# Spiking-trace attention, causal token mixing and a gated MLP over eight steps

A Trainium2 kernel in raw Bass, and a series of changes to it. Each change is traced through the code, then its result is given.

The kernel first updates the spike traces and the attention state in chunks: gpsimd and DVE form the products, PE transposes them and ACT evacuates PSUM. The attention is projected to tokens, normalised and turned into q, k, v and feature tiles of 128 tokens, whose gram blocks go through `comp` to the DRAM scratch `comp_d`. SP reads the blocks back into `cc` one half at a time, and `solve_setup`, `solve_rows` and `solve_end` turn them into causal mixing weights, with gpsimd building `gn` from `cc`, `rsum` and `bk`. The weights pass through `w_d` to the back phase, which mixes values, adds the residual, normalises, applies the MLP and stores `out`. Each engine runs its own instruction stream, and semaphore counts, some of them given starting credits by SP, order one stream against another.

## The inputs

The reference program's inputs, by name, type and shape:

~~~text
x: int32 [8, 256]
fside_BSS_pre_trace: float32 [8, 256, 256]
fside_BSS_post_trace: float32 [8, 256, 256]
fside_BSS_attention: float32 [8, 256, 256]
L0_tok_latent_pre_weight: float32 [1, 256, 256]
L0_tok_latent_post_weight: float32 [1, 256, 256]
L0_tok_latent_pre_tau_s: float32 [1, 256, 256]
L0_tok_latent_post_tau_s: float32 [1, 256, 256]
L0_tok_v_w: float32 [128, 256]
L0_tok_v_b: float32 [128]
L0_attn_W_qkvb: float32 [1544, 128]
L0_attn_W_o: float32 [128, 512]
L0_attn_ln_g: float32 [128]
L0_attn_ln_b: float32 [128]
L0_ffn_and_w1: float32 [160, 160]
L0_ffn_and_b1: float32 [160]
L0_ffn_and_w2: float32 [160, 160]
L0_ffn_and_b2: float32 [160]
L0_ffn_or_w1: float32 [160, 160]
L0_ffn_or_b1: float32 [160]
L0_ffn_or_w2: float32 [160, 160]
L0_ffn_or_b2: float32 [160]
L0_ffn_xor_w1: float32 [160, 160]
L0_ffn_xor_b1: float32 [160]
L0_ffn_xor_w2: float32 [160, 160]
L0_ffn_xor_b2: float32 [160]
~~~

## The kernel

This version passes the check below. Parts that the changes do not touch are left out, as marked.

~~~python
from contextlib import ExitStack
import numpy as np
import concourse.bass as bass
from concourse import mybir
F32 = mybir.dt.float32
I32 = mybir.dt.int32
ALU = mybir.AluOpType
ACT = mybir.ActivationFunctionType
AX_X = mybir.AxisListType.X
P = 128
STEPS = 8
NEUR = 256
E = 128
HEADS, DH = 8, 64
NT = STEPS * NEUR // P
NPT = P // STEPS
HALVES = NEUR // P
SB = 2
CH = STEPS // SB
FEAT = 2 * 2 * DH
XW = 2 * DH + 2
QW = 4
NQ = P // 32
COMP = 2 * HEADS * STEPS + 3 * HEADS
OFF_SUM, OFF_BETA = 2 * HEADS * STEPS, 2 * HEADS * STEPS + 2 * HEADS
GE = 160
HID = 3 * GE
GIN = 8
DT = 0.001
EPS = 1e-5
ROUND = 12582912.0
C_ID, C_M16, C_M4, C_CAUS, C_RAMP, C_IOTA, C_STRI = 0, 128, 144, 148, 212, 276, 292
C_ALL = 356
PAIRS = NT // 2
ROWS_AHEAD = 4
GROUPS = NT // 4
TWO_PAIRS = 31
def av(t, off, *dims, parts=P, p0=0):
    a = t[:]
    step = a.ap[0][0]
    return bass.AP(a.tensor, a.offset + p0 * step + off, [[step, parts]] + [list(d) for d in dims])
def build(nc, spk_rows, spk_cols, pre, post, att, wpre, wpost, tpre, tpost, vwT, vb, wqkvT, woT, lng, lnb,
          w1, w2, b2, consts, out):
    ctx = ExitStack()
    with ctx:
        def sb(name, shape, dt=F32):
            return ctx.enter_context(nc.sbuf_tensor(name, shape, dt))
        def sem(name):
            return ctx.enter_context(nc.semaphore(name))
        cst = sb("cst", [P, C_ALL])
        X = sb("X", [P, 2, 2 * HEADS * XW])
        spk_i = X[:, 0, 0:STEPS * NEUR].bitcast(I32)
        vst = sb("vst", [P, NT * HEADS * DH])
        attT = vst[:, 0:2 * NEUR * STEPS]
        spk_f = vst[:, 2 * NEUR * STEPS:3 * NEUR * STEPS]
        spk_m = vst[:, 3 * NEUR * STEPS:4 * NEUR * STEPS]
        col_i = sb("col_i", [P, HALVES * STEPS], I32)
        col_f = sb("col_f", [P, HALVES * STEPS])
        col_m = sb("col_m", [P, HALVES * STEPS])
        lat = sb("lat", [P, 4, HALVES * NEUR])
        F = sb("F", [P, 2, 2 * HEADS * FEAT])
        FT = sb("FT", [P, HEADS, 2, 2, P])
# ... lines 63 to 85 left out
        xs = sb("xs", [P, 2, P])
        comp = sb("comp", [P, 2, COMP])
        gmask = sb("gmask", [P, 2 * HEADS * 32])
        cc = sb("cc", [P, STEPS * COMP])
        rsum = sb("rsum", [P, STEPS, 2 * HEADS])
        beta = sb("beta", [P, STEPS, HEADS])
        bk = sb("bk", [P, STEPS, HEADS])
        gn = sb("gn", [P, STEPS * HEADS * STEPS])
        an = sb("an", [P, STEPS * HEADS * STEPS])
        inv = sb("inv", [P, STEPS * HEADS * STEPS])
        prod = sb("prod", [P, 2, HEADS * STEPS * STEPS])
        nn = sb("nn", [P, STEPS * HEADS * STEPS])
        den = sb("den", [P, STEPS * HEADS])
        wc = sb("wc", [P, STEPS * HEADS * STEPS])
        wt = sb("wt", [P, 2, 2, HEADS * STEPS])
# ... lines 101 to 113 left out
        U = sb("U", [P, 2, 2, GIN])
        UT = sb("UT", [GIN, 2, 2, P])
# ... lines 116 to 125 left out
        comp_d = nc.dram_tensor("comp_scratch", (NT * P, COMP), F32, kind="Internal").ap()
        w_d = nc.dram_tensor("w_scratch", (NT * P, HEADS * STEPS), F32, kind="Internal").ap()
        pqk = ctx.enter_context(nc.psum_tensor("pqk", [P, 1024], F32))
        pv = ctx.enter_context(nc.psum_tensor("pv", [P, 512], F32))
        ptr = ctx.enter_context(nc.psum_tensor("ptr", [P, 2, 512], F32))
        pgr = ctx.enter_context(nc.psum_tensor("pgr", [P, 2, 512], F32))
        pms = ctx.enter_context(nc.psum_tensor("pms", [P, 512], F32))
        ident = cst[:, C_ID:C_ID + P]
        pback = [pms, pv]
        phid = [pqk[:], pgr[:].rearrange("p u n -> p (u n)")]
        s_cst, s_tau, s_wgt, s_spk, s_w = (sem(n) for n in (
            "consts_in", "taus_in", "latent_weights_in", "spikes_in", "weights_in"))
        s_trace = [sem(f"trace_in{k}") for k in range(CH)]
        s_exp = sem("latent_exp_done")
        s_lat = sem("latents_ready")
        s_dve = sem("vector_step")
        s_prod, s_pre, s_dpost = sem("pool_products"), sem("pre_trace_ready"), sem("post_trace_decayed")
        s_anew, s_atr, s_aev = sem("attention_new"), sem("attention_transposed"), sem("attention_evacuated")
        s_hmm, s_hev, s_htr, s_htok = sem("h_product"), sem("h_evacuated"), sem("h_transposed"), sem("h_in_tokens")
        s_var, s_rstd, s_hb = sem("variance_ready"), sem("rstd_ready"), sem("h_plus_bias_ready")
        s_x, s_xtr, s_xT = sem("x_ready"), sem("x_transposed"), sem("xT_ready")
        s_xs, s_qk, s_v = sem("x_staged"), sem("qk_product"), sem("v_product")
        s_bev = sem("beta_evacuated")
        s_relu, s_vev = sem("relu_done"), sem("v_evacuated")
        s_f, s_ftr, s_fev = sem("features_ready"), sem("features_transposed"), sem("features_evacuated")
        s_gram, s_comp = sem("gram_ready"), sem("blocks_ready")
        s_cout = [sem("blocks_stored0"), sem("blocks_stored1")]
        s_cused = sem("blocks_read")
        s_scale, s_gstep, s_gn = sem("solve_scales_ready"), sem("pool_solve_step"), sem("gn_ready")
        s_cin, s_wc, s_wout = sem("blocks_loaded"), sem("mix_weights_solved"), sem("mix_weights_stored")
        s_bload = [sem("back_tiles_loaded0"), sem("back_tiles_loaded1")]
        s_wexp = sem("mix_weights_expanded")
        s_oT, s_oTs, s_y, s_xa = sem("out_product"), sem("out_evacuated"), sem("wo_product"), sem("residual_added")
        s_bvar, s_brstd = sem("back_variance"), sem("back_rstd")
        s_u, s_ut, s_uts = sem("mlp_in_ready"), sem("mlp_in_transposed"), sem("mlp_in_evacuated")
        s_hid, s_mlp = sem("hidden_ready"), sem("hidden_used")
        s_res, s_out = sem("result_ready"), sem("result_stored")
        s_settled = sem("wait_carried")
        block = ctx.enter_context(nc.Block())
        def settled(eng):
            eng.sem_inc(s_settled, 1)
        @block.sync
        def _(sp):
            for credit_of, n in ((s_anew, 4), (s_atr, 2), (s_aev, 2), (s_v, 2),
# ... lines 170 to 172 left out
                                 (s_uts, 2), (s_mlp, 2)):
                sp.sem_inc(credit_of, n)
            sp.dma_start(lat[:, 2, :], tpre.rearrange("(f p) j -> p f j", p=P)).then_inc(s_tau, 16)
            sp.dma_start(lat[:, 3, :], tpost.rearrange("(f p) j -> p f j", p=P)).then_inc(s_tau, 16)
            sp.dma_start(lat[:, 0, :], wpre.rearrange("(f p) j -> p f j", p=P)).then_inc(s_wgt, 16)
            sp.dma_start(lat[:, 1, :], wpost.rearrange("(f p) j -> p f j", p=P)).then_inc(s_wgt, 16)
            with sp.Fori(0, HALVES) as hf:
                for k in range(CH):
                    sp.wait_ge(s_anew, hf * CH + k + 1)
                    settled(sp)
                    for n, src in enumerate((pre, post, att)):
                        sp.dma_start(trace[k][n].rearrange("p (b j) -> p b j", b=SB),
                                     src[SB * k:SB * k + SB, bass.ds(hf * P, P), :].rearrange("b p j -> p b j")
                                     ).then_inc(s_trace[k], 16)
            def store_blocks(t, u):
                sp.wait_ge(s_comp, t + (1 + 2))
                settled(sp)
                sp.wait_ge(s_vev, t + (1 + 1))
                settled(sp)
                sp.dma_start(comp_d[bass.ds(t * P, P), :], comp[:, u, :]).then_inc(s_cout[u], 16)
            def by_neuron(dram, hf):
                return dram[hf * (NT * P // 2):(hf + 1) * (NT * P // 2), :].rearrange("(p s) c -> p (s c)", s=STEPS)
            for hf in range(HALVES):
                with sp.Fori(0, NT // 4) as m:
                    for u in range(2):
                        store_blocks(m * 2 + (hf * (NT // 2) + u), u)
                for u in range(2):
                    sp.wait_ge(s_cout[u], hf * 64 + (64 + 16))
                if hf:
                    sp.wait_ge(s_cused, hf)
                sp.dma_start(cc[:], by_neuron(comp_d, hf)).then_inc(s_cin, 16)
            def store_mix_weights(hf):
                sp.wait_ge(s_wc, hf + 1)
                sp.dma_start(by_neuron(w_d, hf), wc[:]).then_inc(s_wout, 16)
                sp.wait_ge(s_wout, 16 * (hf + 1))
            def load(p, w):
                sp.wait_ge(s_wexp, p * 2 + 1)
                settled(sp)
                sp.wait_ge(s_oT, p * 2 + 1)
                settled(sp)
                for u in range(2):
                    sp.dma_start(wt[:, w, u, :], w_d[bass.ds((p * 2 + u) * P, P), :]).then_inc(s_bload[w], 16)
                    sp.dma_start(vs[:, w, u, :], av(vst, (p * 2 + u) * 512, [1, 512])).then_inc(s_bload[w], 16)
            def store(b):
                sp.wait_ge(s_res, b + 1)
                for t in range(4 * b, 4 * b + 4):
                    sp.dma_start(out[:, t * NPT:(t + 1) * NPT, :].rearrange("t i e -> i t e"),
                                 z_all[:, t * E:(t + 1) * E]).then_inc(s_out, 16)
            sp.wait_ge(s_f, 32 + 16 * NT)
            sp.wait_ge(s_ftr, 16 + 8 * NT)
            store_mix_weights(0)
            for p in range(PAIRS):
                if p == PAIRS // 2:
                    store_mix_weights(1)
                load(p, p % 2)
                if p % 2 and p > 4:
                    store((p - 5) // 2)
            for b in range((PAIRS - 4) // 2, PAIRS // 2):
                store(b)
            sp.wait_ge(s_out, 16 * NT)
        @block.gpsimd
        def _(pool):
            pool.dma_start(spk_i, spk_rows.partition_broadcast(P)).then_inc(s_spk, 16)
            pool.dma_start(col_i[:], spk_cols.rearrange("(f p) b -> p f b", p=P)).then_inc(s_spk, 16)
            pool.dma_start(cst[:], consts).then_inc(s_cst, 16)
            pool.wait_ge(s_lat, 1)
            with pool.Fori(0, HALVES) as hf:
                for k in range(CH):
                    u = k % 2
                    c = hf * CH + k
                    pool.wait_ge(s_trace[k], hf * 48 + 48)
                    pool.wait_ge(s_anew, c + 3)
                    settled(pool)
                    nc.gpsimd.tensor_tensor(dec_post[u].rearrange("p (b j) -> p b j", b=SB),
                                            trace[k][1].rearrange("p (b j) -> p b j", b=SB),
                                            av(lat, hf * NEUR + 3 * 512, [0, SB], [1, NEUR]),
                                            ALU.mult).then_inc(s_dpost, 1)
                    nc.gpsimd.tensor_tensor(new_pre[u].rearrange("p (b j) -> p b j", b=SB),
                                            trace[k][0].rearrange("p (b j) -> p b j", b=SB),
                                            av(lat, hf * NEUR + 2 * 512, [0, SB], [1, NEUR]), ALU.mult)
                    nc.gpsimd.tensor_tensor(inc_pre[u].rearrange("p (b j) -> p b j", b=SB),
                                            av(spk_f, SB * k * NEUR, [NEUR, SB], [1, NEUR]),
                                            av(lat, hf * NEUR, [0, SB], [1, NEUR]), ALU.mult).then_inc(s_prod, 1)
                    pool.wait_ge(s_prod, c + 1)
                    nc.gpsimd.tensor_tensor(new_pre[u], new_pre[u], inc_pre[u], ALU.add).then_inc(s_pre, 1)
            pool.wait_ge(s_w, 16 * 9)
            with pool.Fori(0, 2) as m:
                g0 = m * 2
                for u in range(2):
                    pool.wait_ge(s_var, g0 + (u + 1))
                    nc.gpsimd.tensor_tensor(rstd[:, u, :], veps[:, u, :], mhalf[:], ALU.pow).then_inc(s_rstd, 1)
                    nc.gpsimd.tensor_tensor(av(hb_tok, (g0 + u) * 512, [E, 4], [1, E]),
                                            h_st[:, u, :].rearrange("p (t e) -> p t e", e=E),
                                            av(bet, 0, [0, 4], [1, E]), ALU.add).then_inc(s_hb, 1)
            for hf in range(HALVES):
                pool.wait_ge(s_scale, hf + 1)
                gv = gn[:].rearrange("p (t h s) -> p t h s", t=STEPS, h=HEADS)
                factors = (av(rsum, 0, [0, STEPS], [2, HEADS], [2 * HEADS, STEPS]),
                           av(bk, 0, [HEADS, STEPS], [1, HEADS], [0, STEPS]),
                           av(cst, C_STRI, [STEPS, STEPS], [0, HEADS], [1, STEPS]))
                for n, factor in enumerate(factors):
                    nc.gpsimd.tensor_tensor(gv, gv if n else av(cc, 0, [1, STEPS], [16, HEADS], [COMP, STEPS]), factor,
                                            ALU.mult).then_inc(s_gstep, 1)
                    pool.wait_ge(s_gstep, 3 * hf + n + 1)
                nc.gpsimd.memset(av(gn, 0, [65, STEPS], [8, HEADS]), -1.0).then_inc(s_gn, 1)
            def expand(p, w, u):
                if u == 0:
                    pool.wait_ge(s_bload[w], (p - w) * 32 + 64)
                    pool.wait_ge(s_oT, p * 2 + 1)
                nc.gpsimd.tensor_tensor(wexp[:, w, u].rearrange("p h (i t) -> p h i t", t=STEPS),
                                        av(wt, (2 * w + u) * 64, [STEPS, HEADS], [0, NPT], [1, STEPS]),
                                        av(cst, C_M16, [0, HEADS], [1, NPT], [0, STEPS]),
                                        ALU.mult).then_inc(s_wexp, 1)
            def power(p, n):
                pool.wait_ge(s_bvar, p * 2 + (n + 1))
                nc.gpsimd.tensor_tensor(rstd[:, n, 0:2], veps[:, n, 0:2], mhalf[:, 0:2], ALU.pow).then_inc(s_brstd, 1)
            for p in range(2):
                expand(p, p, 0)
                expand(p, p, 1)
            with pool.Fori(0, PAIRS // 2 - 1) as m:
                for w in range(2):
                    p = m * 2 + w
                    power(p, 0)
                    power(p, 1)
                    expand(p + 2, w, 0)
                    expand(p + 2, w, 1)
            for p in range(PAIRS - 2, PAIRS):
                power(p, 0)
                power(p, 1)
        @block.scalar
        def _(act):
            act.wait_ge(s_tau, 32)
            nc.scalar.activation(lat[:, 2:4, :], lat[:, 2:4, :], ACT.Exp, scale=-1.0).then_inc(s_exp, 1)
            act.wait_ge(s_exp, 1)
            nc.scalar.activation(lat[:, 2:4, :], lat[:, 2:4, :], ACT.Exp, scale=-DT).then_inc(s_exp, 1)
            act.wait_ge(s_wgt, 32)
            nc.scalar.activation(lat[:, 0:2, :], lat[:, 0:2, :], ACT.Exp).then_inc(s_exp, 1)
            act.dma_start(vw[:], vwT.rearrange("(c p) e -> p c e", p=P)).then_inc(s_w, 16)
            act.dma_start(vbias[:], vb).then_inc(s_w, 16)
            act.dma_start(wqkv[:], wqkvT).then_inc(s_w, 16)
            act.dma_start(wo[:], woT.rearrange("(c p) e -> p c e", p=P)).then_inc(s_w, 16)
            act.dma_start(gam[:], lng.partition_broadcast(P)).then_inc(s_w, 16)
            act.dma_start(bet[:], lnb.partition_broadcast(P)).then_inc(s_w, 16)
            act.dma_start(w1s[:], w1.rearrange("r k n -> k r n")).then_inc(s_w, 16)
            act.dma_start(w2s[:], w2.partition_broadcast(P)).then_inc(s_w, 16)
            act.dma_start(b2s[:], b2.partition_broadcast(P)).then_inc(s_w, 16)
            def evacuate_attention(c):
                hf, k = divmod(c, CH)
                act.wait_ge(s_atr, c + (1 + 2))
                for b in range(SB):
                    last = nc.scalar.activation(
                        av(attT, hf * (P * STEPS) + SB * k + b, [NEUR * STEPS, 2], [STEPS, P]),
                        ptr[:, c % 2, b * NEUR:(b + 1) * NEUR].rearrange("p (c i) -> p c i", c=2), ACT.Copy)
                last.then_inc(s_aev, 1)
            def evacuate_h(g):
                act.wait_ge(s_hmm, g + 1)
                if g >= 2:
                    act.wait_ge(s_htr, g - 1)
                nc.scalar.activation(hT[:, g % 2, :], pgr[:, g % 2, :], ACT.Identity,
                                     bias=vbias[:]).then_inc(s_hev, 1)
            def keep_x(g):
                act.wait_ge(s_x, g + 1)
                nc.scalar.activation(av(x_tok, g * 512, [1, 512]), x_st[:, g % 2, :], ACT.Copy)
                act.wait_ge(s_xtr, g + 1)
                nc.scalar.activation(av(xT, g * 512, [1, 512]), pms[:], ACT.Copy).then_inc(s_xT, 1)
                act.wait_ge(s_xT, g + 1)
            def stage(t, u):
                act.wait_ge(s_v, t + 1)
                nc.scalar.activation(xs[:, u, :], av(xT, t * P, [1, P]), ACT.Copy).then_inc(s_xs, 1)
            def evacuate_qkv(t, u):
# ... lines 343 to 346 left out
                for first, sign in ((2, 1.0), (2 + DH, -1.0)):
                    for js in (slice(0, HEADS), slice(HEADS, 2 * HEADS)):
                        nc.scalar.activation(xv[:, js, first:first + DH], qk[:, js], ACT.Relu, scale=sign)
                        yield
                nc.scalar.activation(xv[:, :, 0:2], qk[:, :, DH - 2:DH], ACT.Relu, scale=-1.0).then_inc(s_relu, 1)
                yield
                act.wait_ge(s_v, t + (1 + 2))
                act.wait_ge(s_cout[u], (t - u) * 8 + 16)
                nc.scalar.activation(comp[:, u, OFF_BETA:COMP], pms[:, 0:HEADS], ACT.Exp,
                                     scale=-1.0).then_inc(s_bev, 1)
                yield
                nc.scalar.activation(av(vst, t * 512, [1, 512]), pv[:], ACT.Copy).then_inc(s_vev, 1)
                yield
            def evacuate_features(t, between=iter(()), heads=range(HEADS)):
                for h in heads:
                    act.wait_ge(s_ftr, t * 8 + (16 + h + 1))
                    nc.scalar.activation(FT[:, h].rearrange("p r q t -> p (r q t)"), ptr[:, h % 2, :],
                                         ACT.Copy).then_inc(s_fev, 1)
                    next(between, None)
            def some(steps, n):
                for _ in range(n):
                    next(steps)
# ... lines 369 to 406 left out
            def evacuate_out(p, w):
                for u in range(2):
                    act.wait_ge(s_oT, p * 2 + (u + 1 + 3))
                    act.wait_ge(s_y, p * 2 + 1)
                    nc.scalar.activation(oT[:, w, u].rearrange("p c t -> p (c t)"), ptr[:, u, :],
                                         ACT.Copy).then_inc(s_oTs, 1)
            def evacuate_mlp_in(p, w):
                act.wait_ge(s_ut, p + (1 + 2))
                act.wait_ge(s_hid, p * 2 + 1)
                nc.scalar.activation(UT[:, w].rearrange("k u t -> k (u t)"), pback[w][0:GIN, 2 * P:4 * P],
                                     ACT.Copy).then_inc(s_uts, 1)
# ... lines 418 to 426 left out
        def _(dve):
            count = [0, 0]
            def step(ins):
                ins.then_inc(s_dve, 1)
                count[1] += 1
                return count[0] + count[1]
            def link(ins, meanwhile=iter(())):
                done = step(ins)
                next(meanwhile, None)
                dve.wait_ge(s_dve, done)
            nc.vector.memset(mhalf[:], -0.5)
            nc.vector.memset(U[:], 1.0)
            dve.wait_ge(s_spk, 32)
            nc.vector.tensor_copy(spk_f, spk_i)
            nc.vector.tensor_scalar(spk_m, spk_i, 0.0, None, ALU.not_equal)
            nc.vector.tensor_copy(col_f[:], col_i[:])
            nc.vector.tensor_scalar(col_m[:], col_i[:], 0.0, None, ALU.not_equal)
            dve.wait_ge(s_exp, 3)
            link(nc.vector.tensor_scalar(lat[:, 0:2, :], lat[:, 0:2, :], DT, None, ALU.mult))
            nc.vector.memset(rstd[:], 0.0).then_inc(s_lat, 1)
            def form_attention(c):
                hf, k = divmod(c, CH)
                u = c % 2
                def halves(out_, in0, col, in1, in0_fixed=None, op=ALU.add):
                    for b in range(SB):
                        js = slice(b * NEUR, (b + 1) * NEUR)
                        last = nc.vector.scalar_tensor_tensor(
                            out_[:, js], in0_fixed if in0_fixed is not None else in0[:, js],
                            av(col, hf * STEPS + SB * k + b, [1, 1]), in1[:, js], ALU.mult, op)
                    return last
                dve.wait_ge(s_dpost, c + 1)
                link(halves(new_post, None, col_f, dec_post[u], av(lat, hf * NEUR + 512, [1, NEUR])))
                link(nc.vector.tensor_tensor(mix, new_post, spk_m[:, SB * k * NEUR:SB * (k + 1) * NEUR], ALU.mult))
                dve.wait_ge(s_pre, c + 1)
# ... lines 461 to 466 left out
            def h_statistics(g):
# ... lines 468 to 478 left out
                link(last)
                nc.vector.tensor_scalar(veps[:, u, :], mv[:, u, :, 1], EPS, None, ALU.add).then_inc(s_var, 1)
            def h_normalise(g):
                u = g % 2
                dve.wait_ge(s_rstd, g + 1)
                if g >= 2:
                    dve.wait_ge(s_xT, g - 1)
                for t in range(4):
                    last = nc.vector.tensor_scalar(x_st[:, u, t * E:(t + 1) * E], h_st[:, u, t * E:(t + 1) * E],
                                                   mv[:, u, t, 0:1], rstd[:, u, t:t + 1], ALU.subtract, ALU.mult)
                last.then_inc(s_x, 1)
# ... lines 490 to 496 left out
            def features(t, u, js=range(2 * HEADS)):
                dve.wait_ge(s_relu, t + (1 + 1))
                dve.wait_ge(s_ftr, t * 8 + 8)
                dve.wait_ge(s_cout[u], (t - u) * 8 + 16)
                for j in js:
                    base = u * 2 * HEADS * XW + j * XW
                    nc.vector.scalar_tensor_tensor(
                        F[:, u, j * FEAT:(j + 1) * FEAT].rearrange("p (r d) -> p r d", r=2),
                        av(X, base + 2, [0, 2], [1, 2 * DH]), 1.0, av(X, base, [1, 2], [1, 2 * DH]),
                        ALU.mult, ALU.mult,
                        accum_out=comp[:, u, OFF_SUM + j:OFF_SUM + j + 1]).then_inc(s_f, 1)
            def blocks(t, u):
                dve.wait_ge(s_comp, t + 2)
                dve.wait_ge(s_gram, t + 1)
                link(nc.vector.tensor_tensor(gmask[:].rearrange("p (j i t) -> p j i t", i=QW, t=STEPS),
                                             pgr[:, u, :].rearrange("p (j i t) -> p j i t", i=QW, t=STEPS),
                                             av(cst, C_M4, [0, 2 * HEADS], [1, QW], [0, STEPS]), ALU.mult))
                nc.vector.tensor_reduce(comp[:, u, 0:OFF_SUM].rearrange("p (j t) -> p j t", t=STEPS),
                                        av(gmask, 0, [32, 2 * HEADS], [1, STEPS], [STEPS, QW]), AX_X,
                                        ALU.add).then_inc(s_comp, 1)
            T3 = STEPS * HEADS
            def solve_setup(hf):
                if hf:
                    dve.wait_ge(s_wc, hf)
                nc.vector.memset(nn[:], 0.0)
                link(nc.vector.memset(inv[:], 0.0))
                nc.vector.memset(av(inv, 0, [65, STEPS], [8, HEADS]), 1.0)
                dve.wait_ge(s_cin, hf * 16 + 16)
                ccv = cc[:].rearrange("p (s c) -> p s c", c=COMP)
                nc.vector.reciprocal(rsum[:], ccv[:, :, OFF_SUM:OFF_BETA])
                link(nc.vector.tensor_scalar(beta[:], ccv[:, :, OFF_BETA:COMP], 1.0, None, ALU.add))
                rk = av(rsum, 0, [0, STEPS], [2, HEADS], [2 * HEADS, STEPS])
                an_v = an[:].rearrange("p (t h s) -> p t h s", t=STEPS, h=HEADS)
                link(nc.vector.reciprocal(beta[:], beta[:]))
                nc.vector.tensor_tensor(bk[:], beta[:], av(rsum, 0, [2 * HEADS, STEPS], [2, HEADS]),
                                        ALU.mult).then_inc(s_scale, 1)
                link(nc.vector.tensor_tensor(an_v, av(cc, 8, [1, STEPS], [16, HEADS], [COMP, STEPS]), rk, ALU.mult))
                link(nc.vector.tensor_tensor(an_v, an_v, av(rsum, 1, [2 * HEADS, STEPS], [2, HEADS], [0, STEPS]),
                                             ALU.mult))
                link(nc.vector.tensor_tensor(an_v, an_v, av(cst, C_CAUS, [STEPS, STEPS], [0, HEADS], [1, STEPS]),
                                             ALU.mult))
                link(nc.vector.tensor_reduce(den[:], an[:].rearrange("p (a s) -> p a s", s=STEPS), AX_X, ALU.add))
                link(nc.vector.tensor_scalar(den[:], den[:], EPS, None, ALU.add))
                link(nc.vector.reciprocal(den[:], den[:]))
                link(nc.vector.tensor_scalar(den[:], den[:], float(DH) ** -0.5, None, ALU.mult))
                dve.wait_ge(s_gn, hf + 1)
                dve.sem_inc(s_cused, 1)
            def products(b, coef, t, n):
                return nc.vector.tensor_tensor(av(prod, b * 512, [n * n, HEADS], [n, n], [1, n]),
                                               av(inv, 0, [8, HEADS], [1, n], [T3, n]),
                                               av(coef, t * T3, [8, HEADS], [0, n], [1, n]), ALU.mult)
            def row(dst, b, t, n, negate):
                return nc.vector.tensor_reduce(av(dst, t * T3, [8, HEADS], [1, n]),
                                               av(prod, b * 512, [n * n, HEADS], [n, n], [1, n]), AX_X, ALU.add,
                                               negate=negate)
            def solve_rows(t, n):
                products(0, gn, t, n)
                link(products(1, an, t - 1, n))
                row(inv, 0, t, n, True)
                link(row(nn, 1, t - 1, n, False))
            def solve_end(hf):
                if hf:
                    dve.wait_ge(s_wout, 16 * hf)
                link(products(1, an, STEPS - 1, STEPS))
                link(row(nn, 1, STEPS - 1, STEPS, False))
                link(nc.vector.tensor_tensor(nn[:].rearrange("p (a u) -> p a u", u=STEPS),
                                             nn[:].rearrange("p (a u) -> p a u", u=STEPS),
                                             av(den, 0, [1, STEPS * HEADS], [0, STEPS]), ALU.mult))
                nc.vector.tensor_tensor(wc[:].rearrange("p (u h t) -> p u h t", u=STEPS, h=HEADS),
                                        av(nn, 0, [1, STEPS], [8, HEADS], [T3, STEPS]),
                                        av(beta, 0, [HEADS, STEPS], [1, HEADS], [0, STEPS]),
                                        ALU.mult).then_inc(s_wc, 1)
            def looped(passes, links):
                assert count[1] - before == links, count[1] - before
                count[:] = [0, before + passes * links]
            HT = NT // 2
            dve.wait_ge(s_atr, 2 + CH * HALVES)
            features(0, 0, range(HEADS))
            h_normalise(1)
# ... lines 576 to 608 left out
            def w2v(t):
                return t.rearrange("p (u e) -> p u e", u=2)
            def stats(src, n, meanwhile=iter(())):
                for u in range(2):
                    last = nc.vector.bn_stats(stat[:, u, :], src[:, u * E:(u + 1) * E])
                link(last, meanwhile)
                settled(dve)
                for u in range(2):
                    last = nc.vector.bn_aggr(mv[:, n, u, :], stat[:, u, :])
                link(last)
                nc.vector.tensor_scalar(veps[:, n, 0:2], mv[:, n, 0:2, 1], EPS, None, ALU.add).then_inc(s_bvar, 1)
            def second_layer(p):
                dve.wait_ge(s_mlp, p * 2 + 2)
# ... lines 622 to 632 left out
            def some(steps, n):
                for _ in range(n):
                    next(steps, None)
            def two_norms(p, w, mlp):
                dve.wait_ge(s_y, p * 2 + (2 + 3))
                nc.vector.tensor_tensor(xa[:], av(x_tok, p * 2 * E, [1, 2 * E]), pback[w][:, 0:2 * E],
                                        ALU.add).then_inc(s_xa, 1)
                dve.wait_ge(s_xa, p + (1 + 2))
                stats(xa, 0)
# ... lines 642 to 648 left out
                for u in range(2):
                    last = nc.vector.scalar_tensor_tensor(av(h2_all, p * 2 * E + u * E, [1, E]),
                                                          xn[:, u * E:(u + 1) * E], rstd[:, 0, u:u + 1],
                                                          av(hb_tok, p * 2 * E + u * E, [1, E]), ALU.mult, ALU.add)
                link(last, mlp)
                settled(dve)
# ... lines 655 to 662 left out
                link(nc.vector.scalar_tensor_tensor(w2v(bits[:]), av(z_all, p * 2 * E + 16, [E, 2], [1, 64]), 0.5,
                                                    av(cst, C_RAMP, [0, 2], [1, 64]), ALU.is_gt, ALU.mult), mlp)
                link(nc.vector.tensor_reduce(top[:], bits[:].rearrange("p (n b) -> p n b", b=16), AX_X, ALU.max), mlp)
                rest = step(nc.vector.tensor_scalar(rem[:], top[:], -1.0, 16.0, ALU.mult, ALU.add))
                dve.wait_ge(s_ut, p + 1)
                nc.vector.tensor_copy(U[:, w, :, 4:7], av(z_all, p * 2 * E + 1, [E, 2], [1, 3]))
# ... lines 669 to 674 left out
            def finish(b):
                zb = b * 4 * E
                link(nc.vector.tensor_scalar(opm[:], av(z_all, zb + 1, [E, 4], [1, 3]), 0.5, None, ALU.is_gt))
                nc.vector.tensor_reduce(anyop[:], opm[:], AX_X, ALU.max)
                nc.vector.tensor_scalar(act2[:], av(z_all, zb, [E, 4]), 0.5, 2.0, ALU.is_ge, ALU.mult)
                link(nc.vector.tensor_scalar(nop[:], opm[:], -1.0, 1.0, ALU.mult, ALU.add))
                dve.wait_ge(s_mlp, b * 4 + (4 + 2))
                nc.vector.tensor_tensor(y[:].rearrange("p v r o -> p (v r) o"), y[:].rearrange("p v r o -> p (v r) o"),
                                        av(b2s, 0, [0, 8], [1, 3]), ALU.add)
                nc.vector.tensor_tensor(opm[:, :, 1], opm[:, :, 1], nop[:, :, 0], ALU.mult)
                nc.vector.tensor_tensor(opm[:, :, 2], nop[:, :, 0], nop[:, :, 1], ALU.mult)
                link(nc.vector.tensor_tensor(act2[:], act2[:], anyop[:], ALU.mult))
                link(nc.vector.tensor_tensor(y[:], y[:], av(opm, 0, [3, 4], [0, 2], [1, 3]), ALU.mult))
                link(nc.vector.tensor_reduce(res[:], y[:].rearrange("p v r o -> p (v r) o"), AX_X, ALU.add))
                link(nc.vector.tensor_scalar(res[:], res[:], -1.0, 16.0, ALU.max, ALU.min))
                link(nc.vector.tensor_scalar(res[:], res[:], ROUND, ROUND, ALU.add, ALU.subtract))
                link(nc.vector.tensor_scalar(res[:], res[:], 0.0, 15.0, ALU.max, ALU.min))
                link(nc.vector.tensor_tensor(hot[:].rearrange("p (a k) -> p a k", k=16),
                                             av(cst, C_IOTA, [0, 8], [1, 16]), av(res, 0, [1, 8], [0, 16]),
                                             ALU.is_equal))
                hv = hot[:].rearrange("p (v k) -> p v k", k=32)
                link(nc.vector.tensor_tensor(hv, hv, av(act2, 0, [1, 4], [0, 32]), ALU.mult))
                zo = av(z_all, zb + 80, [E, 4], [1, 32])
                link(nc.vector.tensor_tensor(zo, zo, hv, ALU.add))
                nc.vector.tensor_tensor(av(z_all, zb, [1, 4 * E]), av(h2_all, zb, [1, 4 * E]),
                                        av(z_all, zb, [1, 4 * E]), ALU.add).then_inc(s_res, 1)
            y_pair = [0]
            def back(p, w):
                y_pair[0] = 1 - w
                two_norms(p, w, second_layer(p - 1))
# ... lines 705 to 728 left out
        def _(pe):
            mm, tr = nc.tensor.matmul, nc.tensor.transpose
            pe.wait_ge(s_cst, 16)
            def transpose_attention(c):
                pe.wait_ge(s_anew, c + (1 + 4))
                pe.wait_ge(s_aev, c + 1)
                for n in range(4):
                    last = tr(ptr[:, c % 2, n * P:(n + 1) * P], anew[c % 2][:, n * P:(n + 1) * P], ident)
                last.then_inc(s_atr, 1)
            def h_product(g):
                pe.wait_ge(s_aev, 2 + CH * (1 + g // 2))
                if g >= 2:
                    pe.wait_ge(s_hev, g - 1)
                for c in range(2):
                    last = mm(pgr[:, g % 2, :], vw[:, c, :], av(attT, g * 512 + c * NEUR * STEPS, [1, 512]),
                              start=(c == 0), stop=(c == 1))
                last.then_inc(s_hmm, 1)
            def h_transpose(g, betas=0):
                pe.wait_ge(s_hev, g + 1)
                if g:
                    pe.wait_ge(s_xT, g)
                if betas:
                    pe.wait_ge(s_bev, betas)
                for t in range(4):
                    last = tr(pms[:, t * P:(t + 1) * P], hT[:, g % 2, t * P:(t + 1) * P], ident)
                last.then_inc(s_htr, 1)
            def x_transpose(g, betas=0):
                pe.wait_ge(s_x, g + 1)
                if betas:
                    pe.wait_ge(s_bev, betas)
                for t in range(4):
                    last = tr(pms[:, t * P:(t + 1) * P], x_st[:, g % 2, t * P:(t + 1) * P], ident)
                last.then_inc(s_xtr, 1)
            def project_qk(t, u):
                pe.wait_ge(s_xs, t + 1)
                pe.wait_ge(s_relu, t + 1)
                for n in range(2):
                    last = mm(pqk[:, n * 512:(n + 1) * 512], xs[:, u, :], wqkv[:, n * 512:(n + 1) * 512],
                              start=True, stop=True)
                last.then_inc(s_qk, 1)
            def project_v(t, u):
                pe.wait_ge(s_vev, t + 1)
                mm(pv[:], xs[:, u, :], wqkv[:, 1024:1536], start=True, stop=True)
                mm(pms[:, 0:HEADS], xs[:, u, :], wqkv[:, 1536:1544], start=True, stop=True).then_inc(s_v, 1)
            def gram(t, u, h):
                pe.wait_ge(s_fev, t * 8 + (h + 1 + 2))
                if h == 0:
                    pe.wait_ge(s_comp, t + 1)
                for g in range(NQ):
                    for r in range(2):
                        last = mm(pgr[32 * g:32 * g + 32, u, h * 64:(h + 1) * 64], FT[:, h, r, 0, 32 * g:32 * g + 32],
                                  av(FT, h * 512 + r * 256 + 32 * g, [P, 2], [1, 32]), start=(r == 0), stop=(r == 1))
                if h == HEADS - 1:
                    last.then_inc(s_gram, 1)
            def transpose_head(t, u, h):
                pe.wait_ge(s_f, t * 16 + (32 + 2 * h + 2))
                pe.wait_ge(s_fev, t * 8 + (h + 1))
                for r in range(2):
                    for q in range(2):
                        src = (2 * h + q) * FEAT + r * 2 * DH
                        last = tr(ptr[:, h % 2, (2 * r + q) * P:(2 * r + q + 1) * P], F[:, u, src:src + P], ident)
                last.then_inc(s_ftr, 1)
            def head(t, u, h):
                transpose_head(t, u, h)
                gram(t, u, h - 1)
            def front(t, u):
                transpose_head(t, u, 0)
                project_qk(t + 1, 1 - u)
                project_v(t + 1, 1 - u)
                gram(t - 1, 1 - u, HEADS - 1)
                for h in range(1, HEADS):
                    head(t, u, h)
# ... lines 801 to 867 left out
            def first_layer(p, w):
                pe.wait_ge(s_u, p + 1)
                for u in range(2):
                    last = mm(pback[w][0:GIN, (2 + u) * P:(3 + u) * P], U[:, w, u, :], ident, start=True, stop=True)
                last.then_inc(s_ut, 1)
                pe.wait_ge(s_uts, p + (1 + 2))
                for u in range(2):
                    pe.wait_ge(s_mlp, p * 2 + (u + 1))
                    for r in range(2):
                        last = mm(phid[u][:, r * 512:r * 512 + HID], UT[:, w, u, :], w1s[:, r, :], start=True, stop=True)
                    last.then_inc(s_hid, 1)
# ... lines 879 to 886 left out
def constants():
    c = np.zeros((P, C_ALL), np.float32)
    p = np.arange(P)
    c[p, C_ID + p] = 1
    c[p, C_M16 + p // STEPS] = 1
    c[p, C_M4 + p % 32 // STEPS] = 1
    t = np.arange(STEPS)
    c[:, C_CAUS:C_CAUS + 64] = (t[None, :] <= t[:, None]).astype(np.float32).reshape(-1)
    c[:, C_STRI:C_STRI + 64] = (t[None, :] < t[:, None]).astype(np.float32).reshape(-1)
    c[:, C_RAMP:C_RAMP + 64] = np.tile(16 - np.arange(16), 4)
    c[:, C_IOTA:C_IOTA + 16] = np.arange(16)
    return c
def kernel(**inputs):
# ... lines 900 to 906 left out
    w1 = np.zeros((2, GIN, HID), np.float32)
    for n, op in enumerate(ffn.values()):
        cols = slice(n * GE, (n + 1) * GE)
        for r in range(2):
# ... lines 911 to 913 left out
    arrays = {
        "spk_rows": a["x"].reshape(-1), "spk_cols": a["x"].T,
        "pre": a["fside_BSS_pre_trace"], "post": a["fside_BSS_post_trace"], "att": a["fside_BSS_attention"],
        "wpre": a["L0_tok_latent_pre_weight"][0], "wpost": a["L0_tok_latent_post_weight"][0],
# ... lines 918 to 920 left out
        "w2": np.concatenate([op["w2"][:, 64] for op in ffn.values()]),
        "b2": np.concatenate([op["b2"][64:65] for op in ffn.values()]), "consts": constants(),
    }
    arrays = {k: np.ascontiguousarray(v) for k, v in arrays.items()}
    nc = bacc.Bacc("TRN2", target_bir_lowering=False, num_devices=1)
    args = [nc.dram_tensor(k, v.shape, mybir.dt.from_np(v.dtype), kind="ExternalInput").ap()
            for k, v in arrays.items()]
    out = nc.dram_tensor("out", (STEPS, NEUR, E), F32, kind="ExternalOutput").ap()
# ... lines 929 to 931 left out
~~~

## The check

Each version is built for the chip and then run in the instruction-level simulator with its race detector on. The run must end, and the outputs must be finite and agree with the reference within bounds. A version can fail by a data race (a PSUM bank conflict among them), a semaphore race, a deadlock, NaN or inf, wrong values, a read of memory that it has not written, or a refusal by the build. The simulator fills memory that was never written with NaN and refuses most reads of bytes that still belong to an earlier tile.

## Change 1, to the kernel above

~~~diff
--- before.py
+++ after.py
@@ -199,7 +199,7 @@
                 for u in range(2):
                     sp.wait_ge(s_cout[u], hf * 64 + (64 + 16))
                 if hf:
-                    sp.wait_ge(s_cused, hf)
+                    sp.wait_ge(s_cused, 2 * hf)
                 sp.dma_start(cc[:], by_neuron(comp_d, hf)).then_inc(s_cin, 16)
             def store_mix_weights(hf):
                 sp.wait_ge(s_wc, hf + 1)
@@ -275,6 +275,7 @@
                                             ALU.mult).then_inc(s_gstep, 1)
                     pool.wait_ge(s_gstep, 3 * hf + n + 1)
                 nc.gpsimd.memset(av(gn, 0, [65, STEPS], [8, HEADS]), -1.0).then_inc(s_gn, 1)
+                pool.sem_inc(s_cused, 1)
             def expand(p, w, u):
                 if u == 0:
                     pool.wait_ge(s_bload[w], (p - w) * 32 + 64)
@@ -535,12 +536,13 @@
                                              ALU.mult))
                 link(nc.vector.tensor_tensor(an_v, an_v, av(cst, C_CAUS, [STEPS, STEPS], [0, HEADS], [1, STEPS]),
                                              ALU.mult))
-                link(nc.vector.tensor_reduce(den[:], an[:].rearrange("p (a s) -> p a s", s=STEPS), AX_X, ALU.add))
+                last = nc.vector.tensor_reduce(den[:], an[:].rearrange("p (a s) -> p a s", s=STEPS), AX_X, ALU.add)
+                last.then_inc(s_cused, 1)
+                dve.wait_ge(s_cused, 2 * hf + 1)
                 link(nc.vector.tensor_scalar(den[:], den[:], EPS, None, ALU.add))
                 link(nc.vector.reciprocal(den[:], den[:]))
                 link(nc.vector.tensor_scalar(den[:], den[:], float(DH) ** -0.5, None, ALU.mult))
                 dve.wait_ge(s_gn, hf + 1)
-                dve.sem_inc(s_cused, 1)
             def products(b, coef, t, n):
                 return nc.vector.tensor_tensor(av(prod, b * 512, [n * n, HEADS], [n, n], [1, n]),
                                                av(inv, 0, [8, HEADS], [1, n], [T3, n]),
~~~

`s_cused` is now raised by gpsimd after the `gn` memset and by the `den` reduction, which DVE awaits through `s_cused` in place of `link`, and SP waits for `2 * hf`. Two things are to be checked: whether both engines have finished reading `cc` when SP's wait passes, and whether `dve.wait_ge(s_cused, 2 * hf + 1)` can pass only after the reduction has written `den`.

In half 0 `s_cused` gets two increments, one from the reduction into `den` and one from `pool.sem_inc(s_cused, 1)`. DVE reads `cc` for `rsum`, `beta` and the first `an_v` product, and the `link` on that product is awaited before the reduction is issued. gpsimd reads `cc` only in its `n` = 0 multiply, and awaits `s_gstep` for it before its increment. Half 1's increments need the second load itself, so SP's wait for 2 takes both, and both engines are done with `cc`.

DVE's wait in half 0 is for 1. gpsimd starts three multiplies when the `bk` product raises `s_scale`; DVE meanwhile runs three linked `an_v` products and the reduction. No wait holds gpsimd's increment behind the reduction or behind DVE's wait. If gpsimd is first, the count is 1 with the reduction unfinished, and `nc.vector.tensor_scalar(den[:], den[:], EPS, None, ALU.add)` is released. The Trainium skill's VectorE page says issue order does not protect such a read. A count of 1 has two possible sources, so the semaphore is raced.

Verdict: it fails with a semaphore race.

Result: the version failed with a semaphore race.

~~~text
SemaphoreRace: Pool (I-433) increments semaphore 141:blocks_read from 1 to 2 and is not ordered after DVE (I-1366)'s wait for it >= 1, which can be met by DVE (I-1364) (incremented it to 1) and also by this update: on hardware the wait may pass after either.
~~~

## Change 2, to the kernel above

~~~diff
--- before.py
+++ after.py
@@ -301,12 +301,9 @@
                 power(p, 1)
         @block.scalar
         def _(act):
-            act.wait_ge(s_tau, 32)
-            nc.scalar.activation(lat[:, 2:4, :], lat[:, 2:4, :], ACT.Exp, scale=-1.0).then_inc(s_exp, 1)
-            act.wait_ge(s_exp, 1)
-            nc.scalar.activation(lat[:, 2:4, :], lat[:, 2:4, :], ACT.Exp, scale=-DT).then_inc(s_exp, 1)
-            act.wait_ge(s_wgt, 32)
-            nc.scalar.activation(lat[:, 0:2, :], lat[:, 0:2, :], ACT.Exp).then_inc(s_exp, 1)
+            act.dma_start(spk_i, spk_rows.partition_broadcast(P)).then_inc(s_spk, 16)
+            act.dma_start(col_i[:], spk_cols.rearrange("(f p) b -> p f b", p=P)).then_inc(s_spk, 16)
+            act.dma_start(cst[:], consts).then_inc(s_cst, 16)
             act.dma_start(vw[:], vwT.rearrange("(c p) e -> p c e", p=P)).then_inc(s_w, 16)
             act.dma_start(vbias[:], vb).then_inc(s_w, 16)
             act.dma_start(wqkv[:], wqkvT).then_inc(s_w, 16)
@@ -316,6 +313,12 @@
             act.dma_start(w1s[:], w1.rearrange("r k n -> k r n")).then_inc(s_w, 16)
             act.dma_start(w2s[:], w2.partition_broadcast(P)).then_inc(s_w, 16)
             act.dma_start(b2s[:], b2.partition_broadcast(P)).then_inc(s_w, 16)
+            act.wait_ge(s_tau, 32)
+            nc.scalar.activation(lat[:, 2:4, :], lat[:, 2:4, :], ACT.Exp, scale=-1.0).then_inc(s_exp, 1)
+            act.wait_ge(s_exp, 1)
+            nc.scalar.activation(lat[:, 2:4, :], lat[:, 2:4, :], ACT.Exp, scale=-DT).then_inc(s_exp, 1)
+            act.wait_ge(s_wgt, 32)
+            nc.scalar.activation(lat[:, 0:2, :], lat[:, 0:2, :], ACT.Exp).then_inc(s_exp, 1)
             def evacuate_attention(c):
                 hf, k = divmod(c, CH)
                 act.wait_ge(s_atr, c + (1 + 2))
@@ -526,21 +529,25 @@
                 nc.vector.reciprocal(rsum[:], ccv[:, :, OFF_SUM:OFF_BETA])
                 link(nc.vector.tensor_scalar(beta[:], ccv[:, :, OFF_BETA:COMP], 1.0, None, ALU.add))
                 rk = av(rsum, 0, [0, STEPS], [2, HEADS], [2 * HEADS, STEPS])
+                gv = gn[:].rearrange("p (t h s) -> p t h s", t=STEPS, h=HEADS)
                 an_v = an[:].rearrange("p (t h s) -> p t h s", t=STEPS, h=HEADS)
-                link(nc.vector.reciprocal(beta[:], beta[:]))
+                nc.vector.reciprocal(beta[:], beta[:])
+                nc.vector.tensor_tensor(gv, av(cc, 0, [1, STEPS], [16, HEADS], [COMP, STEPS]), rk, ALU.mult)
+                link(nc.vector.tensor_tensor(an_v, av(cc, 8, [1, STEPS], [16, HEADS], [COMP, STEPS]), rk, ALU.mult))
                 nc.vector.tensor_tensor(bk[:], beta[:], av(rsum, 0, [2 * HEADS, STEPS], [2, HEADS]),
-                                        ALU.mult).then_inc(s_scale, 1)
-                link(nc.vector.tensor_tensor(an_v, av(cc, 8, [1, STEPS], [16, HEADS], [COMP, STEPS]), rk, ALU.mult))
+                                        ALU.mult).then_inc(s_cused, 1)
                 link(nc.vector.tensor_tensor(an_v, an_v, av(rsum, 1, [2 * HEADS, STEPS], [2, HEADS], [0, STEPS]),
                                              ALU.mult))
+                nc.vector.tensor_tensor(gv, gv, av(bk, 0, [HEADS, STEPS], [1, HEADS], [0, STEPS]), ALU.mult)
                 link(nc.vector.tensor_tensor(an_v, an_v, av(cst, C_CAUS, [STEPS, STEPS], [0, HEADS], [1, STEPS]),
                                              ALU.mult))
+                link(nc.vector.tensor_tensor(gv, gv, av(cst, C_STRI, [STEPS, STEPS], [0, HEADS], [1, STEPS]),
+                                             ALU.mult))
+                nc.vector.memset(av(gn, 0, [65, STEPS], [8, HEADS]), -1.0)
                 link(nc.vector.tensor_reduce(den[:], an[:].rearrange("p (a s) -> p a s", s=STEPS), AX_X, ALU.add))
                 link(nc.vector.tensor_scalar(den[:], den[:], EPS, None, ALU.add))
                 link(nc.vector.reciprocal(den[:], den[:]))
                 link(nc.vector.tensor_scalar(den[:], den[:], float(DH) ** -0.5, None, ALU.mult))
-                dve.wait_ge(s_gn, hf + 1)
-                dve.sem_inc(s_cused, 1)
             def products(b, coef, t, n):
                 return nc.vector.tensor_tensor(av(prod, b * 512, [n * n, HEADS], [n, n], [1, n]),
                                                av(inv, 0, [8, HEADS], [1, n], [T3, n]),
~~~

The change builds `gn` on DVE in `solve_setup`, raises `s_cused` instead of `s_scale` at `bk`, and issues the `spk_i`, `col_i` and `cst` loads on the scalar queue ahead of the exponentials. Two things are to be checked: whether every wait in the gpsimd block still has an instruction that satisfies it, and whether each count on `s_spk` and `s_cst` still means that its buffers have fully landed.

The gpsimd block still runs `pool.wait_ge(s_scale, hf + 1)`, and the diff takes the matching increment away from the `bk` product, which now raises `s_cused`. That wait has lost its partner and would park gpsimd. It stands behind the attention loop and the `rstd` loop, however, so another fault is met long before it.

The gpsimd block also still opens with its own loads of `spk_i`, `col_i` and `cst`, while the scalar block now opens with the same three. Four DMAs raise `s_spk` to 64 where DVE waits for 32, and two raise `s_cst` to 32 where PE waits for 16. Both `spk_i` loads write the same bytes of `X` from two queues with no wait between them; the DMA page of the Trainium skill gives a completion semaphore as the only ordering. The harm is real: 32 can be two landed copies of `spk_i` with `col_i` still in flight, and `nc.vector.tensor_copy(col_f[:], col_i[:])` then reads early. The unordered double write at the queue heads is a data race.

Verdict: it fails with a data race.

Result: the version failed with a data race.

~~~text
RaceCondition: Single-core race (core 0)
WRITE(X) without proper synchronization with prior op WRITE(X) that updates spikes_in to 16, but this WRITE only waited on spikes_in >= 0. Both are SDMA packets (numbered per (queue, engine) ring, over the whole run, in the order their producers registered them): prior is packets on HWDGE queue of Activation (qActDynamicHW) engines 0,1,2,3,4,5,6,7,8,9,10,11,12,13,14,15 (#0 on engine 0); current is packets on SWDGE queue 0 (qPoolDynamic) engines 0,1,2,3,4,5,6,7,8,9,10,11,12,13,14,15 (#0 on engine 0): different DMA queues, and nothing but a waited semaphore orders packets across queues. Remedy:  [cut]
[cut]
~~~

## Change 3, to the kernel above

~~~diff
--- before.py
+++ after.py
@@ -151,7 +151,6 @@
         s_gram, s_comp = sem("gram_ready"), sem("blocks_ready")
         s_cout = [sem("blocks_stored0"), sem("blocks_stored1")]
         s_cused = sem("blocks_read")
-        s_scale, s_gstep, s_gn = sem("solve_scales_ready"), sem("pool_solve_step"), sem("gn_ready")
         s_cin, s_wc, s_wout = sem("blocks_loaded"), sem("mix_weights_solved"), sem("mix_weights_stored")
         s_bload = [sem("back_tiles_loaded0"), sem("back_tiles_loaded1")]
         s_wexp = sem("mix_weights_expanded")
@@ -232,9 +231,6 @@
             sp.wait_ge(s_out, 16 * NT)
         @block.gpsimd
         def _(pool):
-            pool.dma_start(spk_i, spk_rows.partition_broadcast(P)).then_inc(s_spk, 16)
-            pool.dma_start(col_i[:], spk_cols.rearrange("(f p) b -> p f b", p=P)).then_inc(s_spk, 16)
-            pool.dma_start(cst[:], consts).then_inc(s_cst, 16)
             pool.wait_ge(s_lat, 1)
             with pool.Fori(0, HALVES) as hf:
                 for k in range(CH):
@@ -264,17 +260,6 @@
                     nc.gpsimd.tensor_tensor(av(hb_tok, (g0 + u) * 512, [E, 4], [1, E]),
                                             h_st[:, u, :].rearrange("p (t e) -> p t e", e=E),
                                             av(bet, 0, [0, 4], [1, E]), ALU.add).then_inc(s_hb, 1)
-            for hf in range(HALVES):
-                pool.wait_ge(s_scale, hf + 1)
-                gv = gn[:].rearrange("p (t h s) -> p t h s", t=STEPS, h=HEADS)
-                factors = (av(rsum, 0, [0, STEPS], [2, HEADS], [2 * HEADS, STEPS]),
-                           av(bk, 0, [HEADS, STEPS], [1, HEADS], [0, STEPS]),
-                           av(cst, C_STRI, [STEPS, STEPS], [0, HEADS], [1, STEPS]))
-                for n, factor in enumerate(factors):
-                    nc.gpsimd.tensor_tensor(gv, gv if n else av(cc, 0, [1, STEPS], [16, HEADS], [COMP, STEPS]), factor,
-                                            ALU.mult).then_inc(s_gstep, 1)
-                    pool.wait_ge(s_gstep, 3 * hf + n + 1)
-                nc.gpsimd.memset(av(gn, 0, [65, STEPS], [8, HEADS]), -1.0).then_inc(s_gn, 1)
             def expand(p, w, u):
                 if u == 0:
                     pool.wait_ge(s_bload[w], (p - w) * 32 + 64)
@@ -301,12 +286,9 @@
                 power(p, 1)
         @block.scalar
         def _(act):
-            act.wait_ge(s_tau, 32)
-            nc.scalar.activation(lat[:, 2:4, :], lat[:, 2:4, :], ACT.Exp, scale=-1.0).then_inc(s_exp, 1)
-            act.wait_ge(s_exp, 1)
-            nc.scalar.activation(lat[:, 2:4, :], lat[:, 2:4, :], ACT.Exp, scale=-DT).then_inc(s_exp, 1)
-            act.wait_ge(s_wgt, 32)
-            nc.scalar.activation(lat[:, 0:2, :], lat[:, 0:2, :], ACT.Exp).then_inc(s_exp, 1)
+            act.dma_start(spk_i, spk_rows.partition_broadcast(P)).then_inc(s_spk, 16)
+            act.dma_start(col_i[:], spk_cols.rearrange("(f p) b -> p f b", p=P)).then_inc(s_spk, 16)
+            act.dma_start(cst[:], consts).then_inc(s_cst, 16)
             act.dma_start(vw[:], vwT.rearrange("(c p) e -> p c e", p=P)).then_inc(s_w, 16)
             act.dma_start(vbias[:], vb).then_inc(s_w, 16)
             act.dma_start(wqkv[:], wqkvT).then_inc(s_w, 16)
@@ -316,6 +298,12 @@
             act.dma_start(w1s[:], w1.rearrange("r k n -> k r n")).then_inc(s_w, 16)
             act.dma_start(w2s[:], w2.partition_broadcast(P)).then_inc(s_w, 16)
             act.dma_start(b2s[:], b2.partition_broadcast(P)).then_inc(s_w, 16)
+            act.wait_ge(s_tau, 32)
+            nc.scalar.activation(lat[:, 2:4, :], lat[:, 2:4, :], ACT.Exp, scale=-1.0).then_inc(s_exp, 1)
+            act.wait_ge(s_exp, 1)
+            nc.scalar.activation(lat[:, 2:4, :], lat[:, 2:4, :], ACT.Exp, scale=-DT).then_inc(s_exp, 1)
+            act.wait_ge(s_wgt, 32)
+            nc.scalar.activation(lat[:, 0:2, :], lat[:, 0:2, :], ACT.Exp).then_inc(s_exp, 1)
             def evacuate_attention(c):
                 hf, k = divmod(c, CH)
                 act.wait_ge(s_atr, c + (1 + 2))
@@ -526,21 +514,25 @@
                 nc.vector.reciprocal(rsum[:], ccv[:, :, OFF_SUM:OFF_BETA])
                 link(nc.vector.tensor_scalar(beta[:], ccv[:, :, OFF_BETA:COMP], 1.0, None, ALU.add))
                 rk = av(rsum, 0, [0, STEPS], [2, HEADS], [2 * HEADS, STEPS])
+                gv = gn[:].rearrange("p (t h s) -> p t h s", t=STEPS, h=HEADS)
                 an_v = an[:].rearrange("p (t h s) -> p t h s", t=STEPS, h=HEADS)
-                link(nc.vector.reciprocal(beta[:], beta[:]))
+                nc.vector.reciprocal(beta[:], beta[:])
+                nc.vector.tensor_tensor(gv, av(cc, 0, [1, STEPS], [16, HEADS], [COMP, STEPS]), rk, ALU.mult)
+                link(nc.vector.tensor_tensor(an_v, av(cc, 8, [1, STEPS], [16, HEADS], [COMP, STEPS]), rk, ALU.mult))
                 nc.vector.tensor_tensor(bk[:], beta[:], av(rsum, 0, [2 * HEADS, STEPS], [2, HEADS]),
-                                        ALU.mult).then_inc(s_scale, 1)
-                link(nc.vector.tensor_tensor(an_v, av(cc, 8, [1, STEPS], [16, HEADS], [COMP, STEPS]), rk, ALU.mult))
+                                        ALU.mult).then_inc(s_cused, 1)
                 link(nc.vector.tensor_tensor(an_v, an_v, av(rsum, 1, [2 * HEADS, STEPS], [2, HEADS], [0, STEPS]),
                                              ALU.mult))
+                nc.vector.tensor_tensor(gv, gv, av(bk, 0, [HEADS, STEPS], [1, HEADS], [0, STEPS]), ALU.mult)
                 link(nc.vector.tensor_tensor(an_v, an_v, av(cst, C_CAUS, [STEPS, STEPS], [0, HEADS], [1, STEPS]),
                                              ALU.mult))
+                link(nc.vector.tensor_tensor(gv, gv, av(cst, C_STRI, [STEPS, STEPS], [0, HEADS], [1, STEPS]),
+                                             ALU.mult))
+                nc.vector.memset(av(gn, 0, [65, STEPS], [8, HEADS]), -1.0)
                 link(nc.vector.tensor_reduce(den[:], an[:].rearrange("p (a s) -> p a s", s=STEPS), AX_X, ALU.add))
                 link(nc.vector.tensor_scalar(den[:], den[:], EPS, None, ALU.add))
                 link(nc.vector.reciprocal(den[:], den[:]))
                 link(nc.vector.tensor_scalar(den[:], den[:], float(DH) ** -0.5, None, ALU.mult))
-                dve.wait_ge(s_gn, hf + 1)
-                dve.sem_inc(s_cused, 1)
             def products(b, coef, t, n):
                 return nc.vector.tensor_tensor(av(prod, b * 512, [n * n, HEADS], [n, n], [1, n]),
                                                av(inv, 0, [8, HEADS], [1, n], [T3, n]),
~~~

The change moves the `gn` computation from gpsimd into `solve_setup`, drops its three semaphores, and moves the `spk_i`, `col_i` and `cst` loads to the scalar queue ahead of the exponentials. Two things are to be checked: whether each DVE read of `gn`, `bk` and `beta` follows a wait covering its write, and whether all reads of `cc` are complete when `bk` raises `s_cused`.

`nc.vector.reciprocal(beta[:], beta[:])` and the first `gv` product stand ahead of the linked first `an_v` product on a strict FIFO engine, so that link's wait covers both writes. The `bk` product reads `beta` after it. The second `an_v` link covers `bk`, and only then does `gv` times `bk` run. The third `an_v` link covers that `gv` write before the `C_STRI` product, whose own link precedes the diagonal memset. The linked `den` reduction follows the memset and is awaited before `products(0, gn, t, n)` can read `gn`. Each read has a semaphore wait after its write, which the VectorE page of the Trainium skill asks for.

The reads of `cc` are those for `rsum`, `beta`, `gv` and `an_v`, and the last is linked before `bk` is issued. gpsimd reads `cc` no more. One increment per half makes SP's wait for `hf` = 1 mean that half 0's `bk` product is finished, hence every read before it. The moved loads still give `s_spk` 32 and `s_cst` 16, as DVE and PE await.

Verdict: it passes the check.

Result: the version passed the check.
